# A change to a kernel

A Trainium2 kernel in raw Bass. Each change is traced through the code before it is run; then its result is given, and at the end why.

## The inputs

From the reference program:

~~~python
kernel_name = 'mk_flamingo_gated_d2_seqx_r4_70f2af'
~~~

The reference program's inputs, by name, type and shape:

~~~text
x: float32 [4, 512, 256]
ctx_1024: float32 [4, 64, 256]
mask_1x1xSxS2_ik0: int32 [1, 1, 512, 64]
g_xattn: float32 [2]
g_ffn: float32 [2]
L0_xattn_Wq: float32 [256, 256]
L0_xattn_Wk: float32 [256, 256]
L0_xattn_Wv: float32 [256, 256]
L0_xattn_Wo: float32 [256, 256]
L0_ffn_Wr: float32 [256, 8]
L0_ffn_br: float32 [8]
L0_ffn_W1: float32 [8, 256, 1024]
L0_ffn_b1: float32 [8, 1024]
L0_ffn_W2: float32 [8, 1024, 512]
L0_ffn_b2: float32 [8, 512]
L0_ffn_W3: float32 [8, 512, 256]
L0_ffn_b3: float32 [8, 256]
L1_xattn_Wq_w: float32 [256, 256]
L1_xattn_Wq_b: float32 [256]
L1_xattn_Wk_w: float32 [256, 256]
L1_xattn_Wk_b: float32 [256]
L1_xattn_Wv_w: float32 [256, 256]
L1_xattn_Wv_b: float32 [256]
L1_xattn_Wo_w: float32 [256, 256]
L1_xattn_Wo_b: float32 [256]
L1_ffn_gate_w: float32 [2, 256]
L1_ffn_w1: float32 [2, 256, 1024]
L1_ffn_b1: float32 [2, 1024]
L1_ffn_w2: float32 [2, 1024, 256]
L1_ffn_b2: float32 [2, 256]
L1_ffn_sw1: float32 [256, 1024]
L1_ffn_sb1: float32 [1024]
L1_ffn_sw2: float32 [1024, 256]
L1_ffn_sb2: float32 [256]
~~~

## The kernel

This version passes the check below. Parts that the changes do not touch are left out, as marked.

~~~python
import numpy as np
from contextlib import ExitStack
import concourse.bass as bass
from concourse import mybir
F32 = mybir.dt.float32
F32R = mybir.dt.float32r
BF16 = mybir.dt.bfloat16
I32 = mybir.dt.int32
ALU = mybir.AluOpType
ACT = mybir.ActivationFunctionType
AX = mybir.AxisListType
B, S, D = 4, 512, 256
# ... lines 13 to 15 left out
P = 128
T = B * S
NT = T // P
# ... lines 19 to 22 left out
E0, F1, F2 = 8, 1024, 512
E1, FH = 2, 1024
M1, M2, MH = F1 // P, F2 // P, FH // P
SLOT = 256
HALVES = SLOT // P
SLOTS0 = T // SLOT + E0 - 1
# ... lines 29 to 34 left out
BITS = 4
HIDDEN_BANKS = (2, 3, 6, 7)
# ... lines 37 to 44 left out
def normalise(nc, pool, mv, half, tmp, rstd, shift, step, count):
    def link(ins):
# ... lines 47 to 49 left out
        pool.wait_ge(step, count)
    link(nc.gpsimd.tensor_scalar(half, mv[:, :, 1], EPS, -0.5, ALU.add, ALU.mult))
    for _ in range(3):
# ... lines 53 to 58 left out
def normalise_on_vector(nc, dve, mv, var, tmp, rstd, shift, step, q):
    count = 7 * q
    def link(ins):
# ... lines 62 to 64 left out
        dve.wait_ge(step, count)
# ... lines 66 to 89 left out
def sigmoid_attention(nc, k, io):
# ... lines 91 to 93 left out
    LAST = len(NORMS) - 1
# ... lines 95 to 97 left out
    with ctx:
        def sb(name, shape, dt=F32):
            return ctx.enter_context(nc.sbuf_tensor(f"a_{name}", shape, dt))
# ... lines 101 to 122 left out
        warm = sb("warm", [P, 1])
# ... lines 124 to 129 left out
        wh_ok, wl_ok, kp_done, kT_ok, odd_ok, kzh_ok, kzl_ok = (
            sem(n) for n in ("wh_ok", "wl_ok", "kp_done", "kT_ok", "odd_ok", "kzh_ok", "kzl_ok"))
# ... lines 132 to 150 left out
        ps = k["ps"]
        block = ctx.enter_context(nc.Block(no_gpsimd_drain=True))
        @block.sync
        def _(sp):
# ... lines 155 to 179 left out
        def _(pool):
# ... lines 181 to 222 left out
            for q in range(1, LAST):
# ... lines 224 to 232 left out
                else:
# ... lines 234 to 237 left out
                    if b == 1:
# ... lines 239 to 242 left out
                        pool.dma_start(ex, k["xs0"][bass.ds(e * T, SLOT), :].rearrange("(t p) d -> p t d", p=P)).then_inc(ex_ld, 16)
# ... lines 244 to 246 left out
            pool.sem_inc(early.rows_out, 1)
            scatter(B - 2)
        @block.scalar
        def _(act):
            def input_hi(b):
                act.wait_ge(t1_done, b + 1)
                nc.scalar.activation(k["xT_hi"][:, b % 2], ps[:, 0:2, :], ACT.Copy).then_inc(th1_ok, 1)
            def q_hi(b):
# ... lines 255 to 257 left out
                nc.scalar.activation(qT_hi[:, b % 2], ps[:, 2:4, :], ACT.Copy).then_inc(qh_ok, 1)
# ... lines 259 to 265 left out
            def output_hi(b, c):
# ... lines 267 to 269 left out
                nc.scalar.activation(oT_hi[:, c], ps[:, 6 + c, :], ACT.Copy).then_inc(oh_ok, 1)
            act.wait_ge(i_ok, 5)
            flat = kz_hi[:].rearrange("p c b r a n -> p (c b r a n)").rearrange("p (a n) -> p a n", n=P)
            nc.scalar.activation(flat, k["ident"][:, None, :].to_broadcast([P, KZ // P, P]), ACT.Copy, scale=0.0).then_inc(kz0, 1)
            act.wait_ge(k["ctx_ld"], 16)
            nc.scalar.activation(ctx_hi[:], ctx_raw[:, :, :, None, :].to_broadcast([P, C, B, 2, KEYS]), ACT.Copy).then_inc(ctxh_ok, 1)
            act.wait_ge(wk_ld, 16)
            def weights_hi(w):
                nc.scalar.activation(w_hi[:, w], w_raw[:, w], ACT.Copy).then_inc(wh_ok, 1)
# ... lines 279 to 295 left out
            nc.scalar.activation(kT[:].rearrange("p c b n -> p c (b n)"), ps[:, 4:6, 0:B * KEYS], ACT.Copy).then_inc(kT_ok, 1)
            act.wait_ge(odd_ok, 1)
            act.wait_ge(kT_ok, 1)
            act.wait_ge(kz0, KZ_FILLS)
            def spread(j):
                for a in range(2):
                    r = slice(2 * HD * j, 2 * HD * (j + 1))
                    nc.scalar.activation(kz_hi[r, :, :, j, a, :].rearrange("p c b n -> p (c b) n"),
                                         kT[r].rearrange("p c b n -> p (c b) n"), ACT.Copy, scale=odd[r, a:a + 1]).then_inc(kzh_ok, 1)
# ... lines 305 to 309 left out
            for s in range(B + 1):
# ... lines 311 to 327 left out
                if s >= 1:
# ... lines 329 to 331 left out
                    nc.scalar.activation(xrT[:], ps[:, 0:2, :], ACT.Copy).then_inc(th2_ok, 1)
                if s < B:
                    output_hi(s, 1)
                if s == B - 1:
                    act.wait_ge(et_done, 1)
                    nc.scalar.activation(early.rows, ps[:, 5, :].rearrange("p (c n) -> p c n", c=C), ACT.Copy).then_inc(et_ok, 1)
# ... lines 338 to 342 left out
        def _(dve):
# ... lines 344 to 400 left out
            def place(b, bank):
# ... lines 402 to 486 left out
        def _(pe):
# ... lines 488 to 600 left out
            pe.wait_ge(kT_ok, 1)
# ... lines 602 to 639 left out
class EarlySlot:
# ... lines 641 to 643 left out
    def __init__(self, nc, k, sb):
# ... lines 645 to 648 left out
        self.nc, self.ps = nc, k["ps"]
        self.w1, self.w2, self.w3 = sb("w1_raw", [P, M1, C, P]), sb("w2_raw", [P, M2, M1, P]), sb("w3_raw", [P, M2, D])
        self.star, self.be = sb("star", [1, 1], I32), sb("star_be", [P, M1 + M2])
# ... lines 652 to 654 left out
        self.rows, self.h2 = k["xn"][:, HALVES:HALVES + C], k["xn"][:, TB:TB + M2]
        self.w1_ld, self.w2_ld, self.w3_ld, self.b_ld = (sem(n) for n in ("ew1_ld", "ew2_ld", "ew3_ld", "eb_ld"))
        self.done, self.gelu_ok, self.y_done, self.y_st = (sem(n) for n in ("eh_done", "eg_ok", "ey_done", "ey_st"))
        self.rows_out = sem("rows_out")
    def load(self, sp, io):
        e = sp.value_load(self.star[0:1, 0:1], min_val=0, max_val=E0 - 1)
        sp.dma_start(self.w1[:], io["W1"][bass.ds(e * P, P)]).then_inc(self.w1_ld, 16)
        sp.dma_start(self.be[:], io["b12"][:, bass.ds(e * (M1 + M2), M1 + M2)]).then_inc(self.b_ld, 16)
        sp.dma_start(self.w2[:], io["W2"][bass.ds(e * P, P)]).then_inc(self.w2_ld, 16)
        sp.dma_start(self.w3[:], io["W3"][bass.ds(e * P, P)]).then_inc(self.w3_ld, 16)
# ... lines 665 to 686 left out
    def third_layer(self, pe, parts):
        pe.wait_ge(self.w3_ld, 16)
        for j in parts:
            pe.wait_ge(self.gelu_ok, M1 + j + 1)
            for t in range(HALVES):
                last = self.nc.tensor.matmul(self.result(t), self.h2[:, j, t * P:(t + 1) * P], self.w3[:, j],
                                             start=j == 0, stop=j == M2 - 1)
                if j == M2 - 1:
                    last.then_inc(self.y_done, 1)
    def gelu(self, act, chunks):
        for m in chunks:
# ... lines 698 to 702 left out
            self.nc.scalar.activation(self.hidden(m), self.bank(m), ACT.Gelu, bias=self.be[:, m:m + 1]).then_inc(self.gelu_ok, 1)
class Head:
    AHEAD = 2
    NORMS = 2 * B
    def __init__(self, nc, k, sb, stack):
        def sem(name):
            return stack.enter_context(nc.semaphore(f"h_{name}"))
# ... lines 710 to 721 left out
    def gather(self, pool, b):
        for t in range(b * TB, (b + 1) * TB):
            pool.indirect_dma_start(out=self.k["xn"][:, t, :], out_offset=None, in_=self.k["ys0"],
                                    in_offset=bass.IndirectOffsetOnAxis(ap=self.k["back0"][:, t:t + 1], axis=0)).then_inc(self.yg_ok[b], 16)
# ... lines 726 to 741 left out
    def norm_chain(self, dve, q):
# ... lines 743 to 746 left out
        nc.vector.tensor_scalar(self.rstd[:, q].bitcast(I32), self.var[:].bitcast(I32), -0.5, float(RSQRT_SEED),
# ... lines 748 to 757 left out
def softmax_attention(nc, k, io):
# ... lines 759 to 768 left out
    with ctx:
        def sb(name, shape, dt=F32):
            return ctx.enter_context(nc.sbuf_tensor(f"s_{name}", shape, dt))
        def sem(name):
            return ctx.enter_context(nc.semaphore(f"s_{name}"))
# ... lines 774 to 782 left out
        mask_i, cap = sb("mask_i", [P, TB, KEYS], I32), sb("cap", [P, TB, KEYS])
# ... lines 784 to 803 left out
        ps = k["ps"]
# ... lines 805 to 809 left out
        def _(sp):
# ... lines 811 to 819 left out
            sp.wait_ge(s_done, NT // 2)
            for h in range(2):
                sp.dma_start(f32(sw2_lo(h)), k["fw"][1, E1, :, h * FH:(h + 1) * FH]).then_inc(f2_ld[h], 16)
        @block.gpsimd
        def _(pool):
            nc.gpsimd.memset(bo[:], 0.0).then_inc(bo0, 1)
# ... lines 826 to 832 stand in the diff
            pool.wait_ge(yg_ok[2], 16 * TB)
            head.gather(pool, 3)
            for n in range(NT + 1):
                if n < NT:
                    pool.wait_ge(mx_ok, n + 1)
                    nc.gpsimd.tensor_tensor(sc[:, n % 3], sc[:, n % 3], top[:, n % 2, :, None].to_broadcast([P, HEADS, KEYS]),
# ... lines 839 to 852 left out
        def _(act):
# ... lines 854 to 864 left out
            def transposed_hi(b, done, ok):
                act.wait_ge(done, b + 1)
                nc.scalar.activation(k["xT_hi"][:, :, b * S:(b + 1) * S], ps[:, 0:2, :], ACT.Copy).then_inc(ok, 1)
# ... lines 868 to 883 left out
            nc.scalar.activation(w_hi[:, WO], w_raw[:, 2 + WO], ACT.Copy).then_inc(wh_ok, 1)
# ... lines 885 to 887 left out
            for h in range(2):
                act.wait_ge(f1_ld[h], 16)
                nc.scalar.activation(sw1_hi(h), f32(sw1_lo(h)), ACT.Copy).then_inc(f1h_ok, 1)
            for n in range(TICKS):
# ... lines 892 to 897 left out
                if r == 3 and 0 <= b - 1 < B:
# ... lines 899 to 901 left out
                    nc.scalar.activation(oT_hi[:], ps[:, 2:4, :], ACT.Copy).then_inc(oh_ok, 1)
                if n in ROWS_AT:
                    transposed_hi(ROWS_AT[n], t2_done, th2_ok)
                if 2 <= n < NT + 2:
# ... lines 906 to 909 left out
                    nc.scalar.activation(pT[:, :, i * P:(i + 1) * P], ps[:, 4:6, :].rearrange("p a (j q) -> p (a j) q", q=P),
                                         ACT.Copy).then_inc(pc_ok, 1)
# ... lines 912 to 917 left out
                if n == NT:
                    act.wait_ge(s_done, NT)
                    for h in range(2):
                        act.wait_ge(f2_ld[h], 16)
                        nc.scalar.activation(sw2_hi(h), f32(sw2_lo(h)), ACT.Copy).then_inc(f2h_ok, 1)
# ... lines 923 to 925 left out
        def _(dve):
# ... lines 927 to 1042 left out
        def _(pe):
# ... lines 1044 to 1195 left out
def routing_steps(nc, k, L, sb, sem):
    E = E1 if L else E0
    lg, pos, meta, xs = (k[f"{n}{L}"] for n in ("lg", "pos", "meta", "xs"))
# ... lines 1199 to 1203 left out
    if L:
        spare = k["lg0"][:].rearrange("p t e -> p (t e)").rearrange("p (n e t) -> p n e t", e=E, t=NT)
        tot, inside, upto = (spare[:, i] for i in range(3))
        place = spare[:, 3].rearrange("p e t -> p (e t)").rearrange("p (t e) -> p t e", e=E)
    else:
        tot, inside, upto = (sb(n, [P, E, NT])[:] for n in ("tot", "inside", "upto"))
        place = sb("place", [P, NT, E])[:]
# ... lines 1211 to 1217 left out
    word = sb("word", [P, E])
    posf = top
    chain_s, consts, oh_ok, pre_ok, pos_ok, scat, meta_ok = (
        sem(n) for n in ("r_chain", "consts", "oh_ok", "pre_ok", "pos_ok", "scat", "meta_ok"))
    if L:
        exp_step = sem("exp_step")
    ps = k["ps"]
    def on_pool(pool, meanwhile):
        for e in range(E):
            nc.gpsimd.memset(rank[:, e:e + 1], float(E - e)).then_inc(consts, 1)
        for j in range(T // SLOT):
            nc.gpsimd.memset(step[:, j:j + 1], float(j * SLOT)).then_inc(consts, 1)
        nc.gpsimd.memset(ones[:], 1.0).then_inc(consts, 1)
        nc.gpsimd.memset(ends[:, 0:1], 0.0).then_inc(consts, 1)
        nc.gpsimd.memset(seen[:, 0:1], 0.0).then_inc(consts, 1)
        nc.gpsimd.memset(meta[:], 0).then_inc(consts, 1)
        nc.gpsimd.memset(inside, 1.0).then_inc(consts, 1)
        pool.wait_ge(consts, E + T // SLOT + 5)
        nc.gpsimd.memset(inside[:, :, 0:1], 0.0).then_inc(consts, 1)
        meanwhile()
        pool.wait_ge(pos_ok, 1)
        for t in range(NT):
            pool.indirect_dma_start(out=xs, out_offset=bass.IndirectOffsetOnAxis(ap=pos[:, t:t + 1], axis=0),
# ... lines 1241 to 1246 left out
    def on_dve(dve, between=lambda step: None):
# ... lines 1248 to 1258 left out
        dve.wait_ge(consts, E + T // SLOT + 6)
# ... lines 1260 to 1277 left out
        link(nc.vector.scalar_tensor_tensor(out=word[:], in0=ends[:, 1:E + 1], scalar=float(1 << BITS), in1=ends[:, 0:E],
                                            op0=ALU.mult, op1=ALU.add))
        link(nc.vector.scalar_tensor_tensor(out=word[:], in0=seen[:, 0:E], scalar=float(1 << 2 * BITS), in1=word[:],
                                            op0=ALU.mult, op1=ALU.add))
        nc.vector.tensor_copy(meta[0:1, 0:E], word[0:1, :]).then_inc(meta_ok, 1)
# ... lines 1283 to 1287 left out
        link(nc.vector.tensor_tensor(place, ps[:, 0, 0:NT * E].rearrange("p (t e) -> p t e", e=E),
                                     tot.rearrange("p e t -> p t e"), ALU.add))
        link(nc.vector.tensor_tensor(place, place, oh[:], ALU.mult))
        link(nc.vector.tensor_reduce(posf[:], place, AX.X, ALU.add))
# ... lines 1292 to 1298 left out
def slots_of(nc, eng, meta, e, most):
    word = eng.value_load(meta[0:1, bass.ds(e, 1)], min_val=0, max_val=(((E0 << BITS) + most) << BITS) + most)
    why = "the table is built with these bounds"
    n0 = nc.s_assert_within(eng.snap(word & ((1 << BITS) - 1)), 0, most - 1, skip_runtime_bounds_check_because=why)
    n1 = nc.s_assert_within(eng.snap((word >> BITS) & ((1 << BITS) - 1)), 0, most, skip_runtime_bounds_check_because=why)
    v = nc.s_assert_within(eng.snap(word >> 2 * BITS), 0, E0, skip_runtime_bounds_check_because=why)
    return n0, n1, v
def experts_phase(nc, k, io):
    BL = M1 + M2
    UNIT_BITS = (E0 * T // P).bit_length() - 1
    ctx = ExitStack()
    with ctx:
        def sb(name, shape, dt=F32):
            return ctx.enter_context(nc.sbuf_tensor(f"e_{name}", shape, dt))
# ... lines 1313 to 1319 left out
        w3_hi, w3_lo = (sb(n, [P, M2, D], F32R) for n in ("w3_hi", "w3_lo"))
        w2_hi, w2_lo = (k[n][:].rearrange("p b c n -> p (b c n)").rearrange("p (m j n) -> p m j n", m=M2, j=M1) for n in ("kz_hi", "kz_lo"))
# ... lines 1322 to 1327 left out
        RING = len(HIDDEN_BANKS)
# ... lines 1329 to 1331 left out
        warm = sb("warm", [P, 2])
        be, be_next = sb("be", [P, BL]), sb("be_next", [P, BL])
# ... lines 1334 to 1336 left out
        h32 = sb("h32", [P, RING, SLOT])
        h_hi, h_lo = sb("h_hi", [P, BL, SLOT], F32R), sb("h_lo", [P, BL, SLOT], F32R)
        yo = k["xn"][:, 0:HALVES]
        b_ld, w1_ld, w3_ld, xg_ld = (sem(n) for n in ("b_ld", "w1_ld", "w3_ld", "xg_ld"))
        y_st = k["y0_st"]
# ... lines 1342 to 1344 left out
        ps, meta, xs, ys = k["ps"], k["meta0"], k["xs0"], k["ys0"]
        LAST, UNITS, BLOCKS = B - 1, T // SLOT, T // P
# ... lines 1347 to 1349 left out
        step, over = sb("r_step", [P, BLOCKS]), sb("r_over", [P, E0, BLOCKS])
        slots, some, ends, seen, ones, word = (sb(n, [P, w]) for n, w in (
            ("r_slots", E0), ("r_some", E0), ("r_ends", E0 + 1), ("r_prior", E0 + 1), ("r_ones", E0), ("r_word", E0)))
        spare, count = sb("r_spare", [P, E0]), sb("r_count", [P, SLOTS0 + 1])
        past, rowf = sb("r_past", [P, SLOTS0 + 1, E0]), sb("r_rowf", [P, SLOTS0 + 1])
        rows = sb("r_rows", [1, SLOTS0 + 1], I32)
        skip, visit, visit_ok = sb("r_skip", [P, SLOTS0 + 1, E0]), sb("r_visit", [1, SLOTS0 + 1], I32), sem("visit_ok")
        rest, full, origin = sb("r_rest", [P, E0]), sb("r_full", [P, E0]), sb("r_start", [P, 2])
        counted, early_at, early_ok = sb("r_counted", [P, SLOTS0 + 1]), sb("r_early", [1, 1], I32), sem("early_ok")
        bounds, posy = sb("r_bounds", [P, E0]), sb("r_posy", [P, NT])
# ... lines 1360 to 1370 stand in the diff
        xu = sb("xu", [P, D])
        yu, hu, w1u = sb("yu", [P, D]), sb("hu", [P, BL, P]), sb("w1u", [P, M1, C, P])
        b3u, one = sb("b3u", [1, D]), sb("one", [1, P])
        u1_ld, u2_ld, u3_ld, ux_ld, ub3_ld = sem("u1_ld"), [sem(f"u2_ld{a}") for a in range(2)], sem("u3_ld"), sem("ux_ld"), sem("ub3_ld")
        ub1_ld, ub2_ld = sem("ub1_ld"), sem("ub2_ld")
        ut_done, ug_ok, uhb_done, ugelu_ok, uy_done, uy_used = (
            sem(n) for n in ("ut_done", "ug_ok", "uhb_done", "ugelu_ok", "uy_done", "uy_used"))
# ... lines 1378 to 1384 left out
        kb_ld, kp_done, vp_done, kT_ok, kTh_ok, kTl_ok = (sem(n) for n in ("kb_ld", "kp_done", "vp_done", "kT_ok", "kTh_ok", "kTl_ok"))
# ... lines 1386 to 1391 left out
        yu_st = k["yu_st"]
        UNIT_BANK = 1
        WORDS = (2 * SLOTS0 + 2 << UNIT_BITS) - 1
        def unit_word(eng, u):
            word = eng.value_load(words[0:1, bass.ds(u, 1)], min_val=0, max_val=WORDS)
            why = "the table is built with these bounds"
            block = nc.s_assert_within(eng.snap(word & ((1 << UNIT_BITS) - 1)), 0, E0 * BLOCKS - 1, skip_runtime_bounds_check_because=why)
            place = nc.s_assert_within(eng.snap(word >> UNIT_BITS), 0, 2 * SLOTS0 + 1, skip_runtime_bounds_check_because=why)
            return block, place
        def unit_expert(eng, u):
            return eng.value_load(whose[0:1, bass.ds(u, 1)], min_val=0, max_val=E0 - 1)
        def unit_count(eng):
            return eng.value_load(meta[0:1, E0 + 2:E0 + 3], min_val=1, max_val=E0)
        block = ctx.enter_context(nc.Block(no_gpsimd_drain=True))
        @block.sync
        def _(sp):
            sp.wait_ge(meta_ok, 4)
            sp.wait_ge(early.done, M1)
            with sp.Fori(0, E0) as e:
                n0, n1, v = slots_of(nc, sp, meta, e, SLOTS0)
                with sp.If(n0 < n1):
                    sp.wait_ge(w1l_ok, v * W1Q + 1)
                    sp.dma_start(w1_raw[:], io["W1"][bass.ds(e * P, P)]).then_inc(w1_ld, 16)
                    sp.wait_ge(be_ok, v + 1)
                    sp.dma_start(be_next[:], io["b12"][:, bass.ds(e * BL, BL)]).then_inc(b_ld, 16)
                    sp.wait_ge(xg_ld, 16)
                    sp.wait_ge(early.done, BL)
                    for h in range(2):
                        sp.wait_ge(w2l_ok, v * M2 + (h + 1) * M2 // 2)
                        cols = slice(h * M2 // 2, (h + 1) * M2 // 2)
                        sp.dma_start(w2_raw[:, cols], io["W2"][bass.ds(e * P, P), cols]).then_inc(w2_ld[h], 16)
                    sp.wait_ge(w3l_ok, v + 1)
                    sp.wait_ge(early.y_done, HALVES)
                    sp.dma_start(w3_raw[:], io["W3"][bass.ds(e * P, P)]).then_inc(w3_ld, 16)
                sp.end_ifs()
            visits = sp.value_load(meta[0:1, E0:E0 + 1], min_val=1, max_val=E0)
            sp.wait_ge(be_ok, visits + 1)
            sp.dma_start(be_next[:, 0:M1], io["b12"][:, 0:M1]).then_inc(w1_ld, 16)
            sp.dma_start(be_next[:, M1:BL], io["b12"][:, M1:BL]).then_inc(b_ld, 16)
            for which in range(2):
                for f in range(E1 + 1):
                    if which and f == 0:
                        sp.wait_ge(w2l_ok, visits * M2 + M2)
# ... lines 1435 to 1440 left out
            sp.wait_ge(rows_ok, 4)
            block, _ = unit_word(sp, 0)
            sp.dma_start(xu[:], xs[bass.ds(block * P, P), :]).then_inc(ux_ld, 16)
            units = unit_count(sp)
            with sp.Fori(0, units) as u:
                e = unit_expert(sp, u)
                ahead, _ = unit_word(sp, u + 1)
                sp.wait_ge(uhb_done, u * BL + M1)
# ... lines 1449 to 1454 stand in the diff
                    sp.dma_start(w2_raw[:, cols], io["W2"][bass.ds(e * P, P), cols]).then_inc(u2_ld[a], 16)
# ... lines 1456 to 1464 stand in the diff
            def bucket_of(s):
                block = pool.value_load(rows[0:1, bass.ds(s, 1)], min_val=0, max_val=E0 * UNITS)
                return xs[bass.ds(block * SLOT, SLOT), :].rearrange("(t p) d -> p t d", p=P)
            def result_in_front_of(s):
                place = pool.value_load(result_at[0:1, bass.ds(s, 1)], min_val=0, max_val=2 * SLOTS0 + 1)
                return ys[bass.ds(place * P, SLOT), :].rearrange("(t p) d -> p t d", p=P)
            def slot(s, e=None):
# ... lines 1472 to 1474 left out
                if e is not None:
                    pool.dma_start(b3e[:], io["b3"][:, bass.ds(e * D, D)]).then_inc(b3_ld, 16)
                pool.dma_start(result_in_front_of(s), yo).then_inc(y_st, 16)
            for j in range(BLOCKS):
                nc.gpsimd.memset(step[:, j:j + 1], float(j * P)).then_inc(consts, 1)
            nc.gpsimd.memset(ones[:], 1.0).then_inc(consts, 1)
            nc.gpsimd.memset(ends[:, 0:1], 0.0).then_inc(consts, 1)
            nc.gpsimd.memset(seen[:, 0:1], 0.0).then_inc(consts, 1)
            nc.gpsimd.memset(first[:, 0:1], 0.0).then_inc(consts, 1)
# ... lines 1484 to 1489 stand in the diff
            for j in range(SLOTS0 + 1):
                nc.gpsimd.memset(count[:, j:j + 1], float(j)).then_inc(consts, 1)
            pool.wait_ge(r_pos_ok, 1)
            for t in range(LAST * TB, NT):
                pool.indirect_dma_start(out=xs, out_offset=bass.IndirectOffsetOnAxis(ap=k["pos0"][:, t:t + 1], axis=0),
                                        in_=k["xn"][:, t, :], in_offset=None).then_inc(k["scat0"], 16)
            nc.clear_and_free_semaphores(k["spent"])
            nc.gpsimd.memset(warm[:], 0.0).then_inc(zero_ok, 1)
            e = pool.value_load(early.star[0:1, 0:1], min_val=0, max_val=E0 - 1)
            pool.dma_start(b3e[:], io["b3"][:, bass.ds(e * D, D)]).then_inc(b3_ld, 16)
            pool.wait_ge(rows_ok, 1)
# ... lines 1501 to 1505 left out
            pool.sem_inc(yu_st, 16)
# ... lines 1507 to 1510 left out
            with pool.Fori(0, E0) as e:
                n0, n1, v = slots_of(nc, pool, meta, e, SLOTS0)
# ... lines 1513 to 1520 left out
            pool.dma_start(result_in_front_of(n1), yo).then_inc(y_st, 16)
            pool.wait_ge(early_ok, 1)
            place = pool.value_load(early_at[0:1, 0:1], min_val=HALVES, max_val=2 * SLOTS0)
            pool.wait_ge(y_used, HALVES)
            pool.dma_start(ys[bass.ds(place * P, SLOT), :].rearrange("(t p) d -> p t d", p=P), early.y).then_inc(early.y_st, 16)
            pool.wait_ge(gate_ok, 1)
            pool.wait_ge(need_ok, 1)
            needs = [pool.value_load(meta[0:1, E0 + 3 + b:E0 + 4 + b], min_val=0, max_val=E0) for b in range(Head.AHEAD)]
# ... lines 1529 to 1535 stand in the diff
        @block.scalar
        def _(act):
            def slot(s, v=None):
                for m in range(BL):
                    act.wait_ge(hb_done, s * BL + m + 2)
                    act.wait_ge(hl_ok, s * BL + m + 1)
                    nc.scalar.activation(h32[:, m % RING], ps[:, HIDDEN_BANKS[m % RING], 0:SLOT], ACT.Gelu,
                                         bias=be[:, m:m + 1]).then_inc(gelu_ok, 1)
                    if v is not None and m in W2_AT:
# ... lines 1545 to 1547 left out
                        nc.scalar.activation(w2_hi[:, i], w2_raw[:, i], ACT.Copy).then_inc(w2h_ok, 1)
                    if v is not None and m == W3_AT:
                        act.wait_ge(w3_ld, 16 * v + 16)
                        act.wait_ge(y_done, (s + 1) * HALVES + 1)
                        nc.scalar.activation(w3_hi[:], w3_raw[:], ACT.Copy).then_inc(w3h_ok, 1)
                    if m == M1 - 1:
                        transposed(s + 1)
            def transposed(s):
                act.wait_ge(gt_done, s + 1)
# ... lines 1557 to 1563 stand in the diff
                    w = slice(h * Q1, (h + 1) * Q1)
                    nc.scalar.activation(w1_hi[:, w], w1_raw[:, w], ACT.Copy).then_inc(w1h_ok, 1)
            early.gelu(act, range(early.SPLIT, BL))
            act.wait_ge(zero_ok, 1)
            first_weights(0)
            transposed(0)
            act.wait_ge(meta_ok, 4)
            with act.Fori(0, E0) as e:
                n0, n1, v = slots_of(nc, act, meta, e, SLOTS0)
                with act.If(n0 < n1):
                    nc.scalar.activation(warm[:, 1:2], warm[:, 0:1], ACT.Gelu)
                    act.wait_ge(be_ok, v + 2)
                    slot(n0, v)
                    with act.If(n0 + 1 < n1):
                        with act.Fori(n0 + 1, n1) as s:
                            slot(s)
                    act.end_ifs()
                    first_weights(v + 1)
                act.end_ifs()
# ... lines 1583 to 1594 stand in the diff
                    if m == M1:
                        act.wait_ge(ub2_ld, 16 * u + 16)
                    act.wait_ge(uhb_done, u * BL + BL + m + 1)
                    nc.scalar.activation(hu[:, m], ps[:, HIDDEN_BANKS[m % RING], 0:P], ACT.Gelu,
# ... lines 1599 to 1609 stand in the diff
                dve.wait_ge(gh_ok, s + 1)
                nc.vector.tensor_tensor(gT_lo[:], ps[:, 0, :].rearrange("p (c n) -> p c n", c=C), f32(gT_hi[:]),
                                        ALU.subtract).then_inc(gl_ok, 1)
            def finish(s, loads):
                dve.wait_ge(b3_ld, 16 * loads)
                dve.wait_ge(y_st, 16 * s)
# ... lines 1616 to 1618 left out
            def slot(s, v, first):
                for m in range(BL):
                    n = s * BL + m
                    dve.wait_ge(gelu_ok, n + 1 + RING)
                    nc.vector.tensor_copy(h_hi[:, m], h32[:, m % RING]).then_inc(hh_ok, 1)
                    dve.wait_ge(hh_ok, n + 1)
                    nc.vector.tensor_tensor(h_lo[:, m], h32[:, m % RING], f32(h_hi[:, m]), ALU.subtract).then_inc(hl_ok, 1)
                    if m == FINISH_AT and not first:
                        finish(s, v + 2)
                    if first:
                        for i in W2_LOW_AT.get(m, ()):
                            dve.wait_ge(w2h_ok, v * M2 + i + 1)
# ... lines 1631 to 1636 left out
            for start, by in ((hl_ok, RING), (w1l_ok, 1), (w2l_ok, M2), (w3l_ok, 1), (be_ok, 1)):
                dve.sem_inc(start, by)
# ... lines 1639 to 1648 left out
            dve.wait_ge(consts, CONSTS)
            link(nc.vector.tensor_tensor(rest[:], ps[:, 1, TB * E0:(TB + 1) * E0], early.gap[:], ALU.add))
            link(nc.vector.tensor_tensor(over[:], rest[:, :, None].to_broadcast([P, E0, BLOCKS]),
                                         step[:, None, :].to_broadcast([P, E0, BLOCKS]), ALU.is_gt))
# ... lines 1653 to 1659 left out
            link(nc.vector.scalar_tensor_tensor(out=word[:], in0=ends[:, 1:E0 + 1], scalar=float(1 << BITS), in1=ends[:, 0:E0],
                                                op0=ALU.mult, op1=ALU.add))
            link(nc.vector.scalar_tensor_tensor(out=word[:], in0=seen[:, 0:E0], scalar=float(1 << 2 * BITS), in1=word[:],
                                                op0=ALU.mult, op1=ALU.add))
            nc.vector.tensor_copy(meta[0:1, 0:E0], word[0:1, :]).then_inc(meta_ok, 1)
# ... lines 1665 to 1670 left out
            link(nc.vector.scalar_tensor_tensor(out=counted[:], in0=count[:], scalar=origin[:, 0:1], in1=count[:], op0=ALU.is_ge, op1=ALU.add))
            link(nc.vector.tensor_scalar(spare[:], full[:], -1.0, float(UNITS), ALU.mult, ALU.add))
            link(nc.vector.tensor_tensor(past[:], count[:, :, None].to_broadcast([P, SLOTS0 + 1, E0]),
                                         ends[:, None, 1:E0 + 1].to_broadcast([P, SLOTS0 + 1, E0]), ALU.is_ge))
            link(nc.vector.tensor_tensor(skip[:], past[:], spare[:, None, :].to_broadcast([P, SLOTS0 + 1, E0]), ALU.mult))
            link(nc.vector.tensor_reduce(rowf[:], skip[:], AX.X, ALU.add))
            link(nc.vector.tensor_tensor(rowf[:], rowf[:], counted[:], ALU.add))
            nc.vector.tensor_copy(rows[:], rowf[0:1, :]).then_inc(rows_ok, 1)
            link(nc.vector.tensor_tensor(skip[:], past[:], half[:, None, :].to_broadcast([P, SLOTS0 + 1, E0]), ALU.mult))
            link(nc.vector.tensor_reduce(rowf[:], skip[:], AX.X, ALU.add))
            link(nc.vector.scalar_tensor_tensor(out=rowf[:], in0=counted[:], scalar=float(HALVES), in1=rowf[:], op0=ALU.mult, op1=ALU.add))
            nc.vector.tensor_scalar(result_at[:, 1:SLOTS0 + 2], rowf[0:1, :], float(HALVES), None, ALU.add).then_inc(rows_ok, 1)
            link(nc.vector.tensor_tensor(past[:], past[:], some[:, None, :].to_broadcast([P, SLOTS0 + 1, E0]), ALU.mult))
# ... lines 1684 to 1686 left out
            link(nc.vector.tensor_tensor_scan(first[:, 1:E0 + 1], ones[:], blocks[:], 0.0, ALU.mult, ALU.add))
            link(nc.vector.tensor_scalar(word_u[:], count[:, 0:E0], float(BLOCKS), float(HALVES << UNIT_BITS), ALU.mult, ALU.add))
            link(nc.vector.scalar_tensor_tensor(out=word_u[:], in0=full[:], scalar=float(HALVES + (HALVES << UNIT_BITS)), in1=word_u[:],
                                                op0=ALU.mult, op1=ALU.add))
            link(nc.vector.scalar_tensor_tensor(out=word_u[:], in0=first[:, 0:E0], scalar=float(1 << UNIT_BITS), in1=word_u[:],
                                                op0=ALU.mult, op1=ALU.add))
# ... lines 1693 to 1702 stand in the diff
                                         bounds[:, None, :].to_broadcast([P, NT, E0]), ALU.is_ge))
            link(nc.vector.tensor_tensor(after[:], after[:], spare[:, None, :].to_broadcast([P, NT, E0]), ALU.mult))
            link(nc.vector.tensor_reduce(gone[:], after[:], AX.X, ALU.add))
            link(nc.vector.tensor_scalar(gone[:], gone[:], -float(P), float(SLOT), ALU.mult, ALU.add))
            link(nc.vector.tensor_tensor(posy[:], posy[:], gone[:], ALU.add))
            nc.vector.tensor_copy(k["back0"][:], posy[:]).then_inc(rows_ok, 1)
# ... lines 1709 to 1731 left out
            with dve.Fori(0, E0) as e:
                n0, n1, v = slots_of(nc, dve, meta, e, SLOTS0)
                with dve.If(n0 < n1):
# ... lines 1735 to 1740 left out
                    dve.wait_ge(gelu_ok, n1 * BL + RING)
# ... lines 1742 to 1753 left out
            for m in range(C):
                last = nc.vector.tensor_scalar(kT.rearrange("p (b c n) -> p b c n", b=B, c=C)[:, :, m, :],
                                               ps[:, UNIT_BANK, m * B * KEYS:(m + 1) * B * KEYS].rearrange("p (b n) -> p b n", b=B),
                                               bk[:, m:m + 1], None, ALU.add)
            last.then_inc(kT_ok, 1)
            dve.wait_ge(kT_ok, 1)
# ... lines 1760 to 1781 left out
        def _(pe):
# ... lines 1783 to 1789 left out
            def slot(s, v):
                pe.wait_ge(gl_ok, s + 1)
                for m in range(M1):
                    if m % Q1 == 0:
                        pe.wait_ge(w1l_ok, W1Q * v + m // Q1 + 2)
                    pe.wait_ge(gelu_ok, s * BL + m + 1)
                    for c in range(C):
                        last = mm3(nc, ps[:, HIDDEN_BANKS[m % RING], 0:SLOT], w1_hi[:, m, c], w1_lo[:, m, c], gT_hi[:, c], gT_lo[:, c], c == 0, c == C - 1)
                    last.then_inc(hb_done, 1)
                transpose_slot(s + 1)
                for m in range(M2):
                    pe.wait_ge(gelu_ok, s * BL + M1 + m + 1)
                    out = ps[:, HIDDEN_BANKS[m % RING], 0:SLOT]
                    if m == 0:
                        pe.wait_ge(w2h_ok, v * M2 + 1)
                        for j in range(M1):
                            pe.wait_ge(hl_ok, s * BL + j + 1 + RING)
                            nc.tensor.matmul(out, w2_hi[:, m, j], h_hi[:, j], start=j == 0, stop=False)
                            nc.tensor.matmul(out, w2_hi[:, m, j], h_lo[:, j], start=False, stop=False)
                    pe.wait_ge(w2l_ok, (v + 1) * M2 + m + 1)
# ... lines 1810 to 1816 left out
                pe.wait_ge(y_used, HALVES * s + 2)
                for j in range(M2):
                    pe.wait_ge(hl_ok, s * BL + M1 + j + 1 + RING)
                    for t in range(HALVES):
                        r = slice(t * P, (t + 1) * P)
                        last = mm3(nc, ps[:, 4 + t, 0:D], h_hi[:, M1 + j, r], h_lo[:, M1 + j, r], w3_hi[:, j], w3_lo[:, j], j == 0, j == M2 - 1)
                        if j == M2 - 1:
# ... lines 1824 to 1830 stand in the diff
            ranked, below, ones = ps[:, 1, 0:TB * E0].rearrange("p (t e) -> p t e", e=E0), k["below"][:], k["ones_b"][:]
            nc.tensor.matmul(ps[:, 1, TB * E0:(TB + 1) * E0], ones, k["r_seen"], start=True, stop=False)
            for i in range(TB):
                nc.tensor.matmul(ps[:, 1, TB * E0:(TB + 1) * E0], ones, r_oh[:, i], start=False, stop=i == TB - 1)
            rank_rows(nc, ranked, below, ones, r_oh[:], k["r_seen"], k["r_base"]).then_inc(r_ranked, 1)
            for m in range(M2):
                early.second_layer(pe, m)
            pe.wait_ge(meta_ok, 4)
            transpose_slot(0)
            early.third_layer(pe, range(M2))
            pe.wait_ge(visit_ok, 1)
            total = pe.value_load(meta[0:1, E0 + 1:E0 + 2], min_val=1, max_val=SLOTS0)
            with pe.Fori(0, total) as s:
                v = pe.value_load(visit[0:1, bass.ds(s, 1)], min_val=0, max_val=E0 - 1)
                slot(s, v)
            def transpose_unit(u):
                pe.wait_ge(ux_ld, 16 * u + 16)
                for c in range(C):
                    last = nc.tensor.transpose(ps[:, 0, c * P:(c + 1) * P], xu[:, c * P:(c + 1) * P], k["ident"][:])
# ... lines 1850 to 1855 stand in the diff
                    last = nc.tensor.matmul(ps[:, UNIT_BANK, m * B * KEYS:(m + 1) * B * KEYS], k["w_raw"][:, 0, c, m * P:(m + 1) * P],
                                            k["ctx_raw"][:, c].rearrange("p b n -> p (b n)"), start=c == 0, stop=c == C - 1)
            last.then_inc(kp_done, 1)
            pe.wait_ge(y_used, HALVES * total + HALVES)
            pe.wait_ge(twice_ok, 1)
            for b in range(B):
# ... lines 1862 to 1865 left out
            units = unit_count(pe)
            with pe.Fori(0, units) as u:
                pe.wait_ge(ug_ok, u + 1)
                pe.wait_ge(u1_ld, 16 * u + 16)
                for m in range(M1):
                    pe.wait_ge(ugelu_ok, u * BL + m + 1)
                    for c in range(C):
                        last = nc.tensor.matmul(ps[:, HIDDEN_BANKS[m % RING], 0:P], w1u[:, m, c], guT[:, c], start=c == 0, stop=c == C - 1)
                    last.then_inc(uhb_done, 1)
                transpose_unit(u + 1)
                for m in range(M2):
                    if m % (M2 // 2) == 0:
                        pe.wait_ge(u2_ld[m // (M2 // 2)], 16 * u + 16)
                    pe.wait_ge(ugelu_ok, u * BL + M1 + m + 1)
                    for j in range(M1):
                        if m == 0:
                            pe.wait_ge(ugelu_ok, u * BL + j + 1 + RING)
                        last = nc.tensor.matmul(ps[:, HIDDEN_BANKS[m % RING], 0:P], w2_raw[:, m, j], hu[:, j], start=j == 0, stop=j == M1 - 1)
                    last.then_inc(uhb_done, 1)
                pe.wait_ge(u3_ld, 16 * u + 16)
                pe.wait_ge(uy_used, u + 1)
                pe.wait_ge(kT_ok, 1)
                for j in range(M2):
                    pe.wait_ge(ugelu_ok, u * BL + M1 + j + 1 + RING)
                    nc.tensor.matmul(ps[:, UNIT_BANK, 0:D], hu[:, M1 + j], w3_raw[:, j], start=j == 0, stop=False)
                pe.wait_ge(ub3_ld, 16 * u + 16)
                nc.tensor.matmul(ps[:, UNIT_BANK, 0:D], one[:], b3u[:], start=False, stop=True).then_inc(uy_done, 1)
            pe.wait_ge(head.n1_ok, 1)
            pe.wait_ge(ug_ok, units + 1)
            for c in range(C):
                if c == UNIT_BANK:
                    pe.wait_ge(uy_used, units + 1)
# ... lines 1898 to 1900 left out
def last_ffn_phase(nc, k, io, out):
    FF = E1 + 1
    UNITS = T // SLOT
    PB = UNITS // B
    ctx = ExitStack()
    with ctx:
        def sb(name, shape, dt=F32):
            return ctx.enter_context(nc.sbuf_tensor(f"f_{name}", shape, dt))
        def sem(name):
            return ctx.enter_context(nc.semaphore(f"f_{name}"))
# ... lines 1911 to 1935 left out
        RING = len(HIDDEN_BANKS)
# ... lines 1937 to 1939 left out
        b_ld, wh_ok, wl_ok, xg_ld, y_st, got, x_ok, o_st = (
            sem(n) for n in ("b_ld", "wh_ok", "wl_ok", "xg_ld", "y_st", "got", "x_ok", "o_st"))
# ... lines 1942 to 1945 left out
        ps, meta, xs, ys = k["ps"], k["meta1"], k["xs1"], k["ys1"]
# ... lines 1947 to 1953 left out
        def _(sp):
# ... lines 1955 to 1965 left out
        def _(pool):
            def slot(s):
                pool.wait_ge(gt_done, s + 1)
                pool.dma_start(xg, xs[bass.ds((s + 1) * SLOT, SLOT), :].rearrange("(t p) d -> p t d", p=P)).then_inc(xg_ld, 16)
                pool.wait_ge(y_used, HALVES * (s + PB) + HALVES + 2)
                pool.dma_start(ys[bass.ds(s * SLOT, SLOT), :].rearrange("(t p) d -> p t d", p=P), yo).then_inc(y_st, 16)
            route.pool(pool, lambda: nc.gpsimd.memset(tick[:], 0.0).then_inc(tick_ok, 1))
            pool.dma_start(ys[SLOTS1 * SLOT:(SLOTS1 + 1) * SLOT, :].rearrange("(t p) d -> p t d", p=P), yg[:, 0:HALVES, :]).then_inc(y_st, 16)
            pool.dma_start(xg, xs[0:SLOT, :].rearrange("(t p) d -> p t d", p=P)).then_inc(xg_ld, 16)
            pool.wait_ge(route.meta_ok, 2)
            for e in range(E1):
                n0, n1, _ = slots_of(nc, pool, meta, e, SLOTS1)
# ... lines 1978 to 1981 left out
            pool.wait_ge(y_st, n1 * 16 + 16)
# ... lines 1983 to 1986 left out
            for t in range(NT):
                if t % 4 == 0 and t:
                    pool.wait_ge(got, 16 * t)
                pool.indirect_dma_start(out=yg[:, t, :], out_offset=None, in_=ys,
                                        in_offset=bass.IndirectOffsetOnAxis(ap=k["pos1"][:, t:t + 1], axis=0)).then_inc(got, 16)
        @block.scalar
        def _(act):
            def weights_hi(n):
                act.wait_ge(w_ld[n % LOADS], 16 * (n // LOADS + 1))
                hi, lo = parts(n)
                nc.scalar.activation(hi, f32(lo), ACT.Copy).then_inc(wh_ok, 1)
            def hidden(q, f, between=lambda m: None):
                for m in range(MH):
                    act.wait_ge(hb_done, q * MH + m + 1)
                    act.wait_ge(hl_ok, q * MH + m + 1)
                    nc.scalar.activation(h32[:, m % RING], ps[:, HIDDEN_BANKS[m % RING], 0:SLOT], ACT.Relu,
                                         bias=b1[:, f * MH + m:f * MH + m + 1]).then_inc(relu_ok, 1)
                    between(m)
            def transposed(s):
                act.wait_ge(gt_done, s + 1)
                nc.scalar.activation(gT_hi[:], ps[:, 0, :].rearrange("p (c n) -> p c n", c=C), ACT.Copy).then_inc(gh_ok, 1)
            act.sem_inc(relu_ok, RING)
# ... lines 2009 to 2013 left out
            for e in range(E1):
                n0, n1, _ = slots_of(nc, act, meta, e, SLOTS1)
# ... lines 2016 to 2023 left out
        def _(dve):
# ... lines 2025 to 2037 left out
            def hidden(q, between=lambda m: None):
                for m in range(MH):
                    n = q * MH + m
                    dve.wait_ge(relu_ok, n + 1 + RING)
                    nc.vector.tensor_copy(h_hi[:, m], h32[:, m % RING]).then_inc(hh_ok, 1)
                    dve.wait_ge(hh_ok, n + 1)
                    nc.vector.tensor_tensor(h_lo[:, m], h32[:, m % RING], f32(h_hi[:, m]), ALU.subtract).then_inc(hl_ok, 1)
# ... lines 2045 to 2056 left out
            dve.sem_inc(hl_ok, RING)
            dve.sem_inc(y_used, 2)
# ... lines 2059 to 2077 left out
            for e in range(E1):
                n0, n1, _ = slots_of(nc, dve, meta, e, SLOTS1)
                with dve.If(n0 < n1):
                    with dve.Fori(n0, n1) as s:
                        hidden(s + PB)
                        transposed(s + 1)
                        dve.wait_ge(y_st, 16 * s + 16)
# ... lines 2085 to 2100 left out
            dve.sem_inc(x_ok, 1)
        @block.tensor
        def _(pe):
# ... lines 2104 to 2110 left out
            def unit(q, f, xh, xl, between=lambda: None):
                for m in range(MH):
                    pe.wait_ge(relu_ok, q * MH + m + 1)
                    w = slice(m * P, (m + 1) * P)
                    for c in range(C):
                        last = mm3(nc, ps[:, HIDDEN_BANKS[m % RING], 0:SLOT], *w1(f, c, w), xh(c), xl(c), c == 0, c == C - 1)
                    last.then_inc(hb_done, 1)
                between()
                for t in range(HALVES):
                    pe.wait_ge(y_used, HALVES * q + t + 1)
                    r = slice(t * P, (t + 1) * P)
                    for j in range(MH):
                        if t == 0:
                            pe.wait_ge(hl_ok, q * MH + j + 1 + RING)
                        last = mm3(nc, ps[:, 4 + t, 0:D], h_hi[:, j, r], h_lo[:, j, r], *w2(f, j), j == 0, j == MH - 1)
                    last.then_inc(y_done, 1)
            def shared(q, u):
                unit(q, E1, lambda c: k["xT_hi"][:, c, bass.ds(u * SLOT, SLOT)],
                     lambda c: k["xT_lo"][:, c, bass.ds(u * SLOT, SLOT)])
# ... lines 2130 to 2143 left out
            for e in range(E1):
                n0, n1, _ = slots_of(nc, pe, meta, e, SLOTS1)
# ... lines 2146 to 2152 left out
def build(nc, io, out):
    ctx = ExitStack()
    with ctx:
        def sb(name, shape, dt=F32):
            return ctx.enter_context(nc.sbuf_tensor(name, shape, dt))
        k = {
            "ps": ctx.enter_context(nc.psum_tensor("psum", [P, 8, 512], F32)),
# ... lines 2160 to 2168 left out
            "pos0": sb("pos0", [P, NT], I32), "pos1": sb("pos1", [P, NT], I32),
            "meta0": sb("meta0", [1, E0 + 5], I32), "meta1": sb("meta1", [1, E1 + 1], I32),
        }
        k["spent"] = []
        table = k["lg1"][:].rearrange("p t e -> p (t e)")
# ... lines 2174 to 2176 left out
        k["scat0"], k["y0_st"], k["yu_st"] = (ctx.enter_context(nc.semaphore(n)) for n in ("scat0", "y0_st", "yu_st"))
# ... lines 2178 to 2185 left out
        with ExitStack() as outer:
            def osb(name, shape, dt=F32):
                return outer.enter_context(nc.sbuf_tensor(name, shape, dt))
            k["zeros"] = osb("zeros", [P, 1024 // P * D])
            k["early"] = EarlySlot(nc, k, osb)
            with ExitStack() as inner:
                def isb(name, shape, dt=F32):
                    return inner.enter_context(nc.sbuf_tensor(name, shape, dt))
# ... lines 2194 to 2252 left out
~~~

## The check

Each version is built for the chip and then run in the instruction-level simulator with its race detector on. The run must end, and the outputs must be finite and agree with the reference within bounds. A version can fail by a data race, a semaphore race, a deadlock, NaN or inf, wrong values, a read of memory that it has not written, or a refusal by the build. The simulator fills memory that was never written with NaN and refuses most reads of bytes that still belong to an earlier tile. The race detector takes semaphore waits and drains, with what follows from them, as order. Queue order serves between TensorE's matmuls and transposes, except in the row-tile case below; on another engine it does not order a compute instruction's write after an earlier compute instruction's read, whatever the distance. It also counts as data races, when nothing orders them, two engines on one PSUM bank and 32-partition quadrant, reads included; two matmuls from different row tiles of one tiling mode into one bank and quadrant; and two Pool instructions in which different Q7 cores both read or both write the same 16 partitions, the cores being counted from each operand's start partition. A wait on an engine's compute instruction covers its earlier compute instructions. Most reads of SBUF or PSUM bytes last written under another tensor's name are refused, padding included.

## Change 1, to the kernel above

~~~diff
--- before.py
+++ after.py
@@ -826,7 +826,7 @@
             nc.gpsimd.memset(gate[:], 0.0).then_inc(gate_ok, 1)
             pool.wait_ge(gate_ok, 1)
             units = pool.value_load(k["meta0"][0:1, E0 + 2:E0 + 3], min_val=1, max_val=E0)
-            pool.wait_ge(k["yu_st"], units * 16 + 16)
+            pool.wait_ge(k["yu_st"], units * 16 + 32)
             nc.gpsimd.tensor_tensor(gate[:, 1:2], gate[:, 0:1], gate[:, 0:1], ALU.add).then_inc(gate_ok, 1)
             pool.wait_ge(gate_ok, 2)
             head.gather(pool, 2)
@@ -1360,11 +1360,12 @@
         after, gone = sb("r_after", [P, NT, E0]), sb("r_gone", [P, NT])
         consts, r_link, r_oh_ok, r_ranked, r_pos_ok, meta_ok, rows_ok = (
             sem(n) for n in ("consts", "r_link", "r_oh_ok", "r_ranked", "r_pos_ok", "meta_ok", "rows_ok"))
-        CONSTS = BLOCKS + SLOTS0 + 1 + E0 + 8
+        CONSTS = BLOCKS + SLOTS0 + 1 + E0 + 9
         blocks, half, first, upto, word_u = (sb(n, [P, w]) for n, w in (
             ("r_blocks", E0), ("r_half", E0), ("r_first", E0 + 1), ("r_upto", E0 + 1), ("r_wordu", E0)))
         mine, theirs, wordf = sb("r_mine", [P, E0 + 2, E0]), sb("r_theirs", [P, E0 + 2, E0]), sb("r_wordf", [P, E0 + 2])
-        words, whose = (sb(n, [1, E0 + 2], I32) for n in ("r_words", "r_whose"))
+        shifted, whose = sb("r_words", [1, E0 + 3], I32), sb("r_whose", [1, E0 + 2], I32)
+        words = shifted[:, 1:]
         result_at = sb("r_result", [1, SLOTS0 + 2], I32)
         beu1, beu2 = sb("beu1", [P, M1]), sb("beu2", [P, M2])
         guT = sb("guT", [P, C, P])
@@ -1449,6 +1450,7 @@
                 sp.dma_start(w1u[:], io["W1"][bass.ds(e * P, P)]).then_inc(u1_ld, 16)
                 sp.wait_ge(uhb_done, u * BL + M1 + 1)
                 sp.dma_start(beu1[:], io["b12"][:, bass.ds(e * BL, M1)]).then_inc(ub1_ld, 16)
+                sp.dma_start(xu[:], xs[bass.ds(ahead * P, P), :]).then_inc(ux_ld, 16)
                 for a in range(2):
                     sp.wait_ge(uhb_done, u * BL + M1 + (a + 1) * M2 // 2)
                     cols = slice(a * M2 // 2, (a + 1) * M2 // 2)
@@ -1456,9 +1458,7 @@
                 sp.wait_ge(uy_done, u + 1)
                 sp.dma_start(w3_raw[:], io["W3"][bass.ds(e * P, P)]).then_inc(u3_ld, 16)
                 sp.dma_start(beu2[:], io["b12"][:, bass.ds(e * BL + M1, M2)]).then_inc(ub2_ld, 16)
-                sp.wait_ge(ut_done, u + 1)
                 sp.dma_start(b3u[:], io["b3"][0:1, bass.ds(e * D, D)]).then_inc(ub3_ld, 16)
-                sp.dma_start(xu[:], xs[bass.ds(ahead * P, P), :]).then_inc(ux_ld, 16)
             sp.wait_ge(fw_st, 16 * 2 * (E1 + 1))
         @block.gpsimd
         def _(pool):
@@ -1484,6 +1484,7 @@
             nc.gpsimd.memset(upto[:, 0:1], 0.0).then_inc(consts, 1)
             nc.gpsimd.memset(result_at[:], 0).then_inc(consts, 1)
             nc.gpsimd.memset(meta[:], 0).then_inc(consts, 1)
+            nc.gpsimd.memset(shifted[:, 0:1], 0).then_inc(consts, 1)
             nc.gpsimd.memset(one[:], 1.0).then_inc(consts, 1)
             for e in range(E0):
                 nc.gpsimd.memset(bounds[:, e:e + 1], float((e + 1) * T)).then_inc(consts, 1)
@@ -1529,7 +1530,7 @@
             pool.wait_ge(y_st, n1 * 16 + 16)
             pool.wait_ge(early.y_st, 16)
             for b in range(Head.AHEAD):
-                pool.wait_ge(yu_st, needs[b] * 16 + 16)
+                pool.wait_ge(yu_st, needs[b] * 16 + 32)
                 nc.gpsimd.tensor_tensor(gate[:, 1:2], gate[:, 0:1], gate[:, 0:1], ALU.add).then_inc(gate_ok, 1)
                 pool.wait_ge(gate_ok, b + 2)
                 head.gather(pool, b)
@@ -1557,7 +1558,6 @@
                 nc.scalar.activation(gT_hi[:], ps[:, 0, :].rearrange("p (c n) -> p c n", c=C), ACT.Copy).then_inc(gh_ok, 1)
             act.sem_inc(gelu_ok, RING)
             act.sem_inc(ugelu_ok, RING)
-            act.sem_inc(uy_used, 1)
             def first_weights(v):
                 act.wait_ge(w1_ld, 16 * v + 16)
                 for h in range(1, W1Q):
@@ -1583,12 +1583,21 @@
             def unit_transposed(u):
                 act.wait_ge(ut_done, u + 1)
                 nc.scalar.activation(guT[:], ps[:, 0, 0:C * P].rearrange("p (c n) -> p c n", c=C), ACT.Copy).then_inc(ug_ok, 1)
+            def result_before(u):
+                word = act.value_load(shifted[0:1, bass.ds(u, 1)], min_val=0, max_val=WORDS)
+                place = nc.s_assert_within(act.snap(word >> UNIT_BITS), 0, 2 * SLOTS0 + 1, skip_runtime_bounds_check_because="the table is built with these bounds")
+                act.wait_ge(kT_ok, 1)
+                act.wait_ge(uy_done, u + 1)
+                act.wait_ge(yu_st, 16 * u + 16)
+                nc.scalar.activation(yu[:], ps[:, UNIT_BANK, 0:D], ACT.Copy).then_inc(uy_used, 1)
+                act.wait_ge(uy_used, u + 1)
+                act.dma_start(ys[bass.ds(place * P, P), :], yu[:]).then_inc(yu_st, 16)
             unit_transposed(0)
             act.wait_ge(rows_ok, 4)
+            act.wait_ge(y_st, 16)
             units = unit_count(act)
+            nc.scalar.activation(warm[:, 1:2], warm[:, 0:1], ACT.Gelu)
             with act.Fori(0, units) as u:
-                _, place = unit_word(act, u)
-                nc.scalar.activation(warm[:, 1:2], warm[:, 0:1], ACT.Gelu)
                 for m in range(BL):
                     if m == 0:
                         act.wait_ge(ub1_ld, 16 * u + 16)
@@ -1599,11 +1608,9 @@
                                          bias=beu1[:, m:m + 1] if m < M1 else beu2[:, m - M1:m - M1 + 1]).then_inc(ugelu_ok, 1)
                     if m == M1 - 1:
                         unit_transposed(u + 1)
-                act.wait_ge(uy_done, u + 2)
-                act.wait_ge(yu_st, 16 * u + 16)
-                nc.scalar.activation(yu[:], ps[:, UNIT_BANK, 0:D], ACT.Copy).then_inc(uy_used, 1)
-                act.wait_ge(uy_used, u + 2)
-                act.dma_start(ys[bass.ds(place * P, P), :], yu[:]).then_inc(yu_st, 16)
+                    if m == RING - 1:
+                        result_before(u)
+            result_before(units)
         @block.vector
         def _(dve):
             def transposed(s):
@@ -1693,10 +1700,10 @@
             link(nc.vector.tensor_tensor(mine[:], count[:, 0:E0 + 2, None].to_broadcast([P, E0 + 2, E0]),
                                          upto[:, None, 0:E0].to_broadcast([P, E0 + 2, E0]), ALU.is_equal))
             link(nc.vector.tensor_tensor(mine[:], mine[:], half[:, None, :].to_broadcast([P, E0 + 2, E0]), ALU.mult))
-            for of_e, table in ((word_u[:], words), (count[:, 0:E0], whose)):
+            for of_e, table in ((word_u[:], words), (count[:, 0:E0], whose[:])):
                 link(nc.vector.tensor_tensor(theirs[:], mine[:], of_e[:, None, :].to_broadcast([P, E0 + 2, E0]), ALU.mult))
                 link(nc.vector.tensor_reduce(wordf[:], theirs[:], AX.X, ALU.add))
-                nc.vector.tensor_copy(table[:], wordf[0:1, :]).then_inc(rows_ok, 1)
+                nc.vector.tensor_copy(table, wordf[0:1, :]).then_inc(rows_ok, 1)
             link(nc.vector.tensor_scalar(spare[:], blocks[:], -1.0, float(BLOCKS), ALU.mult, ALU.add))
             link(nc.vector.tensor_copy(posy[:], k["pos0"][:]))
             link(nc.vector.tensor_tensor(after[:], posy[:, :, None].to_broadcast([P, NT, E0]),
@@ -1824,7 +1831,7 @@
                             last.then_inc(y_done, 1)
             pe.sem_inc(hb_done, 1)
             pe.sem_inc(y_done, HALVES + 1)
-            pe.sem_inc(uhb_done, BL)
+            pe.sem_inc(uhb_done, M1)
             pe.sem_inc(uy_done, 1)
             early.first_layer(pe, range(early.SPLIT, M1))
             pe.wait_ge(r_oh_ok, 1)
@@ -1850,6 +1857,8 @@
                 last.then_inc(ut_done, 1)
             pe.wait_ge(gl_ok, total + 1)
             transpose_unit(0)
+            pe.wait_ge(ut_done, 1)
+            pe.sem_inc(uhb_done, M2)
             pe.wait_ge(k["wa_ld"], 32)
             for m in range(C):
                 for c in range(C):
~~~

### Trace

1. The hunks, in diff order.
 - Softmax phase, Pool: the wait on `yu_st` goes from `units*16+16` to `units*16+32`.
 - Tables: `CONSTS` gains 1. `shifted` is `[1, E0+3]` I32, and `words = shifted[:, 1:]`.
 - SP unit loop: the `xu` load moves up behind the `uhb_done >= u*BL+M1+1` wait. `wait_ge(ut_done, u+1)` is removed.
 - Pool: memset of `shifted[:, 0:1]`.
 - Pool: the `needs[b]` waits gain 16.
 - ACT: `sem_inc(uy_used, 1)` is removed.
 - ACT: new `result_before(u)` at `m == RING-1` and once after the loop, a new wait on `y_st`, and the warm Gelu hoisted out of the loop.
 - DVE: `table[:]` becomes `table`.
 - PE: the initial `uhb_done` goes from BL to M1. M2 is added after `ut_done >= 1`.

2. Constants. BLOCKS step memsets, then `ones, ends, seen, first, upto, result_at, meta, one` (8), E0 `bounds` and SLOTS0+1 `count` make the old sum. The memset of `shifted` makes the 9th. The DVE wait on `consts` therefore still needs every memset.

3. Table indices. DVE writes `words` (10 elements, `wordf` is E0+2 = 10) at 4 bytes past the tensor's start, which is aligned for int32. SP reads `words[u+1]` with u at most 7, so index 8 of 10. ACT reads `shifted[u]` with u at most `units` = 8, of 11. Entry 0 is 0 and entry u is `words[u-1]`. Is entry 0 ordered before ACT's load? Pool memset, then `consts`, then DVE, then `rows_ok`; ACT waits for 4, and increments 3 and 4 are the `words` and `whose` copies. That chain covers both the memset and the table. The tensor grows by 4 bytes, so a space sum can be skipped.

4. `uhb_done`, with BL = 12, M1 = 8, M2 = 4. At the start it is 8. SP at u=0: `w1u` waits for 8 and is met. `beu1` and `xu` wait for 9, which needs the second PE increment, giving 12. Does PE reach that increment without SP? `transpose_unit(0)` needs `ux_ld >= 16`, whose load SP issues before the loop, so there is no cycle. At u=0 the `w2_raw` halves wait for 10 and 12, met by the same increment. ACT's first hidden wait is 13, which is 12 plus PE's first group.

5. Can the `xu` write overtake a transpose that reads it, now that the `ut_done` wait is gone? For u=0 the value 9 comes only after PE's `pe.wait_ge(ut_done, 1)`. For u=1 the wait is 21: 12 initial, 8 of unit 0's first layer, then the group m=0 of its second layer. PE issues `transpose_unit(1)` before that group, matmuls complete in program order as the Trainium skill's page "TensorE: Matmul & The Clock Gate" states, and the wait covers earlier PE instructions. For the last u, the transpose of unit u precedes the same count. The two `xu` DMAs do not overlap either: the transpose between them waited for `ux_ld` 16u+16. The final transpose waits for 16*units+16, which is one load plus `units` loads.

6. The `ut_done` wait that leaves is in front of `b3u` too. Its reader is the last matmul of unit u-1, which increments `uy_done`; SP still has `sp.wait_ge(uy_done, u + 1)`, and with the initial 1 this means unit u-1 is finished. `beu1` keeps its guard: the m=0 group of the second layer waited for `ugelu_ok` over all j below 8.

7. `uy_used` and `uy_done`. Trip u=0: ACT at m=3 waits `kT_ok >= 1`, `uy_done >= 1` (PE's initial increment) and `yu_st >= 16` (`pool.sem_inc(yu_st, 16)`), then makes `uy_used` 1. PE's third layer of unit 0 waits for `uy_used >= 1`, so it now depends on that dummy. A middle trip, u=3: `uy_done >= 4` is unit 2 done, `uy_used` becomes 4, and PE unit 3 waits for 4. Last: `result_before(units)` waits `uy_done >= units+1`, and `uy_used` becomes units+1, which PE's head transpose waits for. Every value matches.

8. Is there a cycle at m=3? ACT of unit u waits for the third layer of unit u-1. PE issues that before unit u's first layer, and it needs gelus ACT has already issued, plus `u3_ld` and `ub3_ld`. SP loads those after `uy_done >= u` for iteration u-1, with no wait on unit u's gelus. `kT_ok` needs DVE and `kp_done`; the PE matmuls for it precede the unit loop. Lines 1742 to 1753 on DVE are left out, but the V work on PE also stands before the units, so it cannot wait for ACT's m=4. No cycle is visible.

9. PSUM bank 1. The reads at `result_before(0)` follow DVE's reads through `kT_ok`, and PE's kp matmuls through `kp_done`. The next PE write into bank 1 waits for `uy_used >= u+1`. During ACT's read PE is in banks 2, 3, 6, 7 and 0. The Trainium skill's PSUM page forbids only a shared bank and quadrant, so these are disjoint. The dummy reads columns 0 to 255 of `ps`, one tensor name throughout, and attention filled both banks of `ps[:, 0:2, :]` before; the bytes are not unwritten.

10. Where does the dummy land? Place 0, rows 0 to 127 of `ys`. Pool's first store also goes to place 0 (`result_at[0]` is 0), rows 0 to 255. Are the two DRAM writes ordered? `act.wait_ge(y_st, 16)` was added for it. Could another increment meet 16? Store 1 follows `finish(1)`, which waits `y_st >= 16`, so only store 0 can. Real places begin at HALVES = 2: `result_at[1:]` adds HALVES, `early_at` has minimum HALVES, and `word_u` has HALVES in its high part. No gathered row is hit.

11. `yu_st`. 16 at first, 32 after the dummy, 16i+32 after the i-th real unit. `needs[b]*16+32` and `units*16+32` therefore name the right store, including `needs` = 0. The `yu` overwrite waits for 16u+16, meaning the previous store has landed; the DMA waits on `uy_used >= u+1` after the copy. All DMA increments are serialised by ACT's waits, so no wait has two candidates.

12. Activation and place. Copy sits in every table set, so the hoisted warm Gelu changes nothing in values. `result_before(u)` takes the place of `words[u-1]`, matching the result that `uy_done >= u+1` announces.

13. Weighing. Counts, tables and buffer reuse all agree. The riskiest new access is the dummy store into `ys` rows 0 to 127, closed by `act.wait_ge(y_st, 16)`; next is the earlier `xu` load, closed by `pe.wait_ge(ut_done, 1)` and PE order. The remaining doubt lies in left-out DVE lines before `kT_ok`. The forecast is that the version should pass.

Verdict before the run: it passes the check (chance of passing: 89 in 100).

### Result

The version passed the check. It also gave the right result on a Trainium2 chip.

## Why change 1 passed

A near version failed with a data race:

~~~text
PsumBankConflict: PSUM bank conflict (core 0): DVE READ(psum) and the earlier Activation READ(psum) both use PSUM bank 1, partitions 0-31, and nothing orders them: the earlier instruction is Activation instruction #216 and engine DVE is only synchronized with Activation instructions through #209.
Prior Instruction I-2477 : ACT Activation wait:S[yu_st]>=R[Activation_tmp_2439] out=[dt.float32@e_yu_set:[[256, 128], [1, 256]]] in=[dt.float32@psum_set+512:[[4096, 128], [1, 256]], 0, 1, 0] func=ActivationFunctionType.Copy  update:S[e_uy_used]++1
[cut]
~~~

From that version to this one:

~~~diff
--- before.py
+++ after.py
@@ -1451,11 +1451,9 @@
                 sp.wait_ge(uhb_done, u * BL + M1 + 1)
                 sp.dma_start(beu1[:], io["b12"][:, bass.ds(e * BL, M1)]).then_inc(ub1_ld, 16)
+                sp.dma_start(xu[:], xs[bass.ds(ahead * P, P), :]).then_inc(ux_ld, 16)
                 for a in range(2):
                     sp.wait_ge(uhb_done, u * BL + M1 + (a + 1) * M2 // 2)
-                    if a:
-                        sp.wait_ge(ut_done, u + 1)
                     cols = slice(a * M2 // 2, (a + 1) * M2 // 2)
                     sp.dma_start(w2_raw[:, cols], io["W2"][bass.ds(e * P, P), cols]).then_inc(u2_ld[a], 16)
-                sp.dma_start(xu[:], xs[bass.ds(ahead * P, P), :]).then_inc(ux_ld, 16)
                 sp.wait_ge(uy_done, u + 1)
                 sp.dma_start(w3_raw[:], io["W3"][bass.ds(e * P, P)]).then_inc(u3_ld, 16)
@@ -1589,4 +1587,5 @@
                 word = act.value_load(shifted[0:1, bass.ds(u, 1)], min_val=0, max_val=WORDS)
                 place = nc.s_assert_within(act.snap(word >> UNIT_BITS), 0, 2 * SLOTS0 + 1, skip_runtime_bounds_check_because="the table is built with these bounds")
+                act.wait_ge(kT_ok, 1)
                 act.wait_ge(uy_done, u + 1)
                 act.wait_ge(yu_st, 16 * u + 16)
@@ -1833,5 +1832,5 @@
             pe.sem_inc(hb_done, 1)
             pe.sem_inc(y_done, HALVES + 1)
-            pe.sem_inc(uhb_done, BL)
+            pe.sem_inc(uhb_done, M1)
             pe.sem_inc(uy_done, 1)
             early.first_layer(pe, range(early.SPLIT, M1))
@@ -1859,4 +1858,6 @@
             pe.wait_ge(gl_ok, total + 1)
             transpose_unit(0)
+            pe.wait_ge(ut_done, 1)
+            pe.sem_inc(uhb_done, M2)
             pe.wait_ge(k["wa_ld"], 32)
             for m in range(C):
~~~

The easiest place to break is the first trip of `result_before`. At u=0 there is no unit result yet, so ACT copies whatever is in `ps[:, UNIT_BANK, 0:D]`, bank 1. DVE reads that bank too, in the `kT` `tensor_scalar` that ends with `last.then_inc(kT_ok, 1)`. The wait `uy_done >= 1` is already met by `pe.sem_inc(uy_done, 1)`, and `yu_st >= 16` by `pool.sem_inc(yu_st, 16)`, so neither orders the two readers. Only `act.wait_ge(kT_ok, 1)` does.

The near version lacks that line. Its message shows an ACT Copy from `psum_set+512` into `e_yu`, waiting on `yu_st` and incrementing `uy_used`, that is the copy in `result_before`, against an unnamed DVE read of bank 1, likely the `kT` one. The deciding rule is in the check and on the skill's PSUM page: two engines may not be on one bank and quadrant at once, reads included. The near version on a chip: not run.

Later trips read after `uy_done >= u+1`, and PE's next bank 1 write waits for `uy_used >= u+1`. The earlier `xu` load stays behind the transpose, on the first trip through the split `uhb_done` start of M1 and then M2 after `ut_done`, and on later trips through PE's order, since the transpose is issued before the counted second-layer group.

The trace in hindsight. Step 9 decided it: "The reads at result_before(0) follow DVE's reads through kT_ok". The recounts agree: table index 8 of 10 and 8 of 11, `uhb_done` 8, 12, 13 and 21, `uy_used` 4 at u=3, `yu_st` 16i+32. Step 8 rested partly on left-out DVE and PE lines, and step 10's order of the stores partly on left-out slot lines. The passing run closes, for the simulator's schedule, the doubt about a cycle through `kT_ok`; the right chip result is a separate run. Step 13 named the `ys` store as the riskiest access, while the near run shows the bank 1 read failing when its wait is absent.

To carry over. When a copy out of PSUM is deferred into the next trip and so gains a dummy first trip, list every other engine that still reads or writes that bank before the first real result, and check for a wait on each, since read against read in one bank and quadrant counts as a conflict.
